# Graph-attention layer with residual and LayerNorm in direct Bass: five hand-synchronised engine programs, software-pipelined over 8 batches of 16 column tiles

A Trainium2 kernel in raw Bass, reviewed for correctness before it was run.

## The reference

~~~python
import numpy as np
import jax
import jax.numpy as jnp
def _softmax(x, axis=-1):
    return jax.nn.softmax(x, axis=axis)
def _gelu(x):
    return jax.nn.gelu(x, approximate=True)
def _silu(x):
    return jax.nn.silu(x)
def _sigmoid(x):
    return jax.nn.sigmoid(x)
def _layernorm(x, axis=-1, eps=1e-5):
    m = jnp.mean(x, axis=axis, keepdims=True)
    v = jnp.var(x, axis=axis, keepdims=True)
    return (x - m) / jnp.sqrt(v + eps)
def _scatter_add(tgt, idx, src, axis=0):
    return tgt.at[idx].add(src)
def _segment_sum(src, seg, n):
    return jax.ops.segment_sum(src, seg, n)
kernel_name = 'mk_adj_resnorm_d1_adj_512_8ec49c'
def setup_inputs(seed: int = 0):
    np.random.seed(seed)
    _w = jnp.asarray
    def _rec_inputs():
        import jax
        import jax.numpy as jnp
        _gk = jax.random.key(seed)
        x = -0.0002928 + 1 * jax.random.normal(jax.random.fold_in(_gk, 1), (8, 2048, 512), jnp.float32)
        _a = jax.random.bernoulli(jax.random.fold_in(_gk, 2), 0.00390625, (8, 2048, 2048))
        adj = _a.astype(jnp.int32)
        return x, adj
    x, adj = _rec_inputs()
    def _L0_gnn_setup():
        import jax, jax.numpy as jnp
        import numpy as np
        ALPHA = 0.2
        def _leaky(x):
            return jnp.where(x >= 0, x, ALPHA * x)
        key = jax.random.key(seed)
        k1, k2, k3, k4 = jax.random.split(key, 4)
        B, N, F_in, F_out = (4, 2048, 512, 512)
        h = jax.random.normal(k1, (B, N, F_in), dtype=jnp.float32)
        W = jax.random.normal(k2, (F_in, F_out), dtype=jnp.float32) * 0.05
        a = jax.random.normal(k3, (2 * F_out, 1), dtype=jnp.float32) * 0.05
        adj = jax.random.randint(k4, (B, N, N), 0, 2, dtype=jnp.int32)
        return {'h': h, 'W': W, 'a': a, 'adj': adj}
    _L0_gnn_all = _L0_gnn_setup()
    _L0_gnn_in = {k: v for k, v in _L0_gnn_all.items() if k in ('W', 'a', )}
    del _L0_gnn_all
    return {
        "x": x,
        "adj": adj,
        "L0_gnn_W": _L0_gnn_in["W"],
        "L0_gnn_a": _L0_gnn_in["a"],
    }
def reference(x, adj, L0_gnn_W, L0_gnn_a):
    import jax
    import jax.numpy as jnp
    def _L0_gnn_ref(h, W, a, adj):
        import jax, jax.numpy as jnp
        import numpy as np
        ALPHA = 0.2
        def _leaky(x):
            return jnp.where(x >= 0, x, ALPHA * x)
        F_out = W.shape[1]
        Wh = jnp.matmul(h, W)
        Wh_sg = jax.lax.stop_gradient(Wh)
        a1 = a[:F_out, 0]
        a2 = a[F_out:, 0]
        s_i = Wh_sg @ a1
        s_j = Wh_sg @ a2
        e = _leaky(s_i[:, :, None] + s_j[:, None, :])
        e = jnp.where(adj > 0, e, jnp.float32(-9000000000000000.0))
        attention = jax.nn.softmax(e, axis=1)
        h_prime = jnp.einsum('bij,bjf->bif', attention, Wh)
        return _leaky(h_prime)
    x = _layernorm(x + _L0_gnn_ref(x, L0_gnn_W, L0_gnn_a, adj), axis=-1)
    return x
_drawn_inputs = setup_inputs
def setup_inputs(seed=0):
    import zlib
    import numpy as np
    out = dict(_drawn_inputs(seed))
    spreads = {}
    factors = {}
    for name, (base, spread) in spreads.items():
        noise = np.random.default_rng([zlib.crc32(name.encode()), seed]).standard_normal(out[name].shape)
        drawn = base * np.exp(spread * noise) if base else spread * noise
        out[name] = jnp.asarray(drawn.astype(out[name].dtype))
    for name, factor in factors.items():
        out[name] = (out[name] * factor).astype(out[name].dtype)
    return out
~~~

## The kernel

A first version; none has passed the check yet.

The kernel computes attention transposed, with j on partitions and i on the free axis, so the softmax over axis 1 is a free-axis reduction and the probabilities feed the PE as stationary operands. Both matmul stages use scaled fp16 hi/lo splits to stay close to fp32. Mask loading, casting, transposing, scoring and splitting run 4 to 9 steps ahead of the output rows. One register loop covers batches 0 to 6, with a static prologue and final batch, and batch-scaled semaphore counts order every hand-over.

~~~python
import concourse.bass as bass
from concourse import mybir
from contextlib import ExitStack
def graph_attention_resnorm(nc, x, adj, w, a, out):
    f32, f16, bf16, i32 = mybir.dt.float32, mybir.dt.float16, mybir.dt.bfloat16, mybir.dt.int32
    ALU, ACT, AX = mybir.AluOpType, mybir.ActivationFunctionType, mybir.AxisListType
    P = 128
    B, N, D = x.shape
    KT = D // P
    STEPS = N // P
    GT = 4
    GROUPS = STEPS // GT
    IT = STEPS // GT
    PAIR = 2
    CHUNKS = 4
    CR = STEPS // CHUNKS
    CS = CHUNKS // PAIR
    XS = 2
    RING = 4
    ALPHA = 0.2
    EPS = 1e-5
    RISE = 1 / ALPHA - 1
    MASKED = -float(2 ** 53)
    SHIFT = 10.0
    TOP = float(2 ** 14)
    TINY = 1e-30
    CAST, TURN, RECT, SCORE, SPLIT = 8, 6, 6, 5, 4
    x_rows = x.rearrange("b (t p) d -> b t p d", p=P)
    out_rows = out.rearrange("b (t p) d -> b p t d", p=P)
    adj_rows = adj.rearrange("b (t p) j -> b p t j", p=P)
    w_rows = w.rearrange("(t p) f -> p t f", p=P)
    a_rows = a.rearrange("(s f) o -> s (f o)", s=2)
    ctx = ExitStack()
    with ctx:
        def sb(name, shape, dt=f32):
            return ctx.enter_context(nc.sbuf_tensor(name, shape, dt))
        def pb(name, shape, dt=f32):
            return ctx.enter_context(nc.psum_tensor(name, shape, dt))
        def sem(name):
            return ctx.enter_context(nc.semaphore(name))
        adj_sb = sb("adj_sb", [P, RING, CR, PAIR * P], i32)
        mask = sb("mask", [P, 2, STEPS, PAIR * P], bf16)
        score = sb("score", [P, 2, N])
        prob_hi = sb("prob_hi", [P, 2 * GT, N], f16)
        prob_lo = sb("prob_lo", [P, 2 * GT, N], f16)
        val_hi = sb("val_hi", [P, 2 * GT, D], f16)
        val_lo = sb("val_lo", [P, 2 * GT, D], f16)
        acc = sb("acc", [P, STEPS, D])
        x_sb = sb("x_sb", [P, 2, D])
        xstat = sb("xstat", [P, 2, D])
        xres = sb("xres", [P, 2, D])
        hrect = sb("hrect", [P, 2, D])
        xt_hi = sb("xt_hi", [P, 2, KT * P], f16)
        xt_lo = sb("xt_lo", [P, 2, KT * P], f16)
        w_hi = sb("w_hi", [P, KT, D], f16)
        w_lo = sb("w_lo", [P, KT, D], f16)
        wa = sb("wa", [P, 2, D])
        si = sb("si", [P, N])
        si_next = sb("si_next", [P, N])
        diag = sb("diag", [P, GT, P])
        ident = sb("ident", [P, P])
        ident_b = sb("ident_b", [P, P], bf16)
        ones = sb("ones", [P, P])
        junk_d = sb("junk_d", [P, 2, D], bf16)
        junk_a = sb("junk_a", [P, 2, D], bf16)
        s1 = sb("s1", [P, STEPS])
        s2_next = sb("s2_next", [P, STEPS])
        s2 = sb("s2", [P, STEPS])
        l1 = sb("l1", [P, STEPS])
        small = sb("small", [P, 16])
        l1max, xmax, xinv, xscale_next, unscale_next = (small[:, c:c + 1] for c in range(5))
        xscale, unscale_cur, unscale_neg, unscale_pos = (small[:, c:c + 1] for c in range(5, 9))
        wmax, wtop, winv, wscale, wunit = (small[:, c:c + 1] for c in range(9, 14))
        peak = sb("peak", [P, 2])
        negm = sb("negm", [P, 2])
        colsum = sb("colsum", [P, 2])
        inv = sb("inv", [P, 2])
        wacol = sb("wacol", [P, 2 * KT])
        bn = sb("bn", [P, IT, 6])
        mv = sb("mv", [P, IT, 2])
        vareps = sb("vareps", [P, IT])
        rstd = sb("rstd", [P, IT])
        half = sb("half", [P, IT])
        w_sb = acc[:, 0:KT, :]
        w_scaled = acc[:, KT:2 * KT, :]
        a_sb = acc[:, 2 * KT:2 * KT + 2, :]
        turned = pb("turned", [P, N], bf16)
        proj = pb("proj", [P, D])
        aux = pb("aux", [P, D])
        main = [pb(f"main{k}", [P, D]) for k in range(IT)]
        start_in = sem("start_in")
        adj_in = [sem(f"adj_in{k}") for k in range(RING)]
        x_in = [sem(f"x_in{k}") for k in range(2)]
        xstat_in = [sem(f"xstat_in{k}") for k in range(2)]
        xres_in = [sem(f"xres_in{k}") for k in range(2)]
        stored = [sem(f"stored{k}") for k in range(GT)]
        const_made = sem("const_made")
        setup_vec = sem("setup_vec")
        wa_part = sem("wa_part")
        setup_act = sem("setup_act")
        setup_pe = sem("setup_pe")
        cast_done = sem("cast_done")
        turn_done = sem("turn_done")
        score_done = sem("score_done")
        rect_done = sem("rect_done")
        leaky_done = sem("leaky_done")
        negm_done = sem("negm_done")
        exp_done = sem("exp_done")
        phi_done = sem("phi_done")
        plo_done = sem("plo_done")
        inv_done = sem("inv_done")
        xt_done = sem("xt_done")
        xhi_done = sem("xhi_done")
        xlo_done = sem("xlo_done")
        proj_done = sem("proj_done")
        vhi_done = sem("vhi_done")
        vlo_done = sem("vlo_done")
        main_done = sem("main_done")
        freed_act = sem("freed_act")
        freed_vec = sem("freed_vec")
        hrect_done = sem("hrect_done")
        hscaled_done = sem("hscaled_done")
        hleaky_done = sem("hleaky_done")
        resid_done = sem("resid_done")
        bn_part = sem("bn_part")
        bn_done = sem("bn_done")
        rstd_part = sem("rstd_part")
        rstd_done = sem("rstd_done")
        norm_done = sem("norm_done")
        sums_vec = sem("sums_vec")
        sums_act = sem("sums_act")
        diag_done = sem("diag_done")
        spread_done = sem("spread_done")
        spread_read = sem("spread_read")
        scale_part = sem("scale_part")
        scale_done = sem("scale_done")
        switched = sem("switched")
        unscale_done = sem("unscale_done")
        passed = sem("passed")
        block = ctx.enter_context(nc.Block())
        def wait(eng, s, b, per_batch, count):
            v = b * per_batch + count
            if not isinstance(v, int) or v > 0:
                eng.wait_ge(s, v)
        def part(eng):
            eng.sem_inc(passed, 1)
        def real(b, l, ahead):
            return not isinstance(b, int) or 0 <= STEPS * b + l + ahead < STEPS * B
        def run(eng, step):
            for l in range(STEPS - CAST - 1, STEPS):
                step(-1, l)
            with eng.Fori(0, B - 1) as b:
                for l in range(STEPS):
                    step(b, l)
            for l in range(STEPS):
                step(B - 1, l)
        def place(b, l):
            return b + l // STEPS, l % STEPS
        @block.sync
        def _(sp):
            sp.dma_start(w_sb, w_rows).then_inc(start_in, 16)
            sp.dma_start(a_sb, a_rows.rearrange("s (o f) -> o s f", o=1).to_broadcast([P, 2, D])).then_inc(start_in, 16)
            def load_stat(b, t):
                wait(sp, sums_vec, b, 2 * STEPS, 2 * (t - 1))
                part(sp)
                wait(sp, sums_act, b, STEPS, t - 1)
                part(sp)
                sp.dma_start(xstat[:, t % 2, :], x_rows[b, t, :, :]).then_inc(xstat_in[t % 2], 16)
            def step(b, l):
                if b != B - 1 if isinstance(b, int) else True:
                    if not isinstance(b, int) and l < STEPS // XS or (isinstance(b, int) and b >= 0 and l < STEPS // XS):
                        for t in range(XS * l, XS * l + XS):
                            load_stat(b + 1, t)
                if real(b, l, CAST + 1):
                    pb_, pt = place(b, l + CAST + 1)
                    for c in range(CS):
                        k = CS * pt + c
                        r, ck = pt // PAIR, CS * (pt % PAIR) + c
                        wait(sp, cast_done, pb_, CS * STEPS, k - RING + 1)
                        part(sp)
                        sp.dma_start(
                            adj_sb[:, k % RING, :, :],
                            adj_rows[pb_, :, CR * ck:CR * ck + CR, r * PAIR * P:(r + 1) * PAIR * P],
                        ).then_inc(adj_in[k % RING], 16)
                if real(b, l, TURN):
                    pb_, pt = place(b, l + TURN)
                    wait(sp, xt_done, pb_, STEPS, pt - 1)
                    part(sp)
                    sp.dma_start(x_sb[:, pt % 2, :], x_rows[pb_, pt, :, :]).then_inc(x_in[pt % 2], 16)
                if isinstance(b, int) and b < 0:
                    return
                if l >= STEPS - GT:
                    t = l - (STEPS - GT)
                    for it in range(IT * t, IT * t + IT):
                        wait(sp, resid_done, b, STEPS, max(it - 1, 0))
                        part(sp)
                        sp.dma_start(xres[:, it % 2, :], x_rows[b, it, :, :]).then_inc(xres_in[it % 2], 16)
                    if t:
                        store(b, t - 1)
                    if t == GT - 1:
                        store(b, t)
            def store(b, t):
                wait(sp, norm_done, b, STEPS, IT * t + IT)
                part(sp)
                sp.dma_start(out_rows[b, :, IT * t:IT * t + IT, :], acc[:, IT * t:IT * t + IT, :]).then_inc(stored[t], 16)
            for t in range(STEPS):
                load_stat(0, t)
            run(sp, step)
            for t in range(GT):
                sp.wait_ge(stored[t], 16 * B)
        @block.gpsimd
        def _(pool):
            nc.gpsimd.memset(ident[:, :], 0.0).then_inc(const_made, 1)
            nc.gpsimd.memset(ones[:, :], 1.0).then_inc(const_made, 1)
            nc.gpsimd.memset(half[:, :], -0.5).then_inc(const_made, 1)
            pool.wait_ge(const_made, 3)
            nc.gpsimd.affine_select(out=ident[:, :], in_=ident[:, :], compare_op=ALU.not_equal, fill=1.0,
                                    base=0, pattern=[[-1, P]], channel_multiplier=1).then_inc(const_made, 1)
            pool.wait_ge(const_made, 4)
            nc.gpsimd.tensor_copy(ident_b[:, :], ident[:, :]).then_inc(const_made, 1)
            def step(b, l):
                if real(b, l, CAST):
                    pb_, pt = place(b, l + CAST)
                    r = pt // PAIR
                    wait(pool, turn_done, pb_, STEPS, PAIR * (r - 1))
                    for c in range(CS):
                        k = CS * pt + c
                        ck = CS * (pt % PAIR) + c
                        wait(pool, adj_in[k % RING], pb_, 16 * CS * STEPS // RING, 16 * (k // RING + 1))
                        part(pool)
                        nc.gpsimd.tensor_scalar(mask[:, r % 2, CR * ck:CR * ck + CR, :], adj_sb[:, k % RING, :, :],
                                                0.0, MASKED, ALU.is_le, ALU.mult).then_inc(cast_done, 1)
                if real(b, l, RECT):
                    pb_, pt = place(b, l + RECT)
                    wait(pool, rect_done, pb_, STEPS, pt + 1)
                    nc.gpsimd.tensor_tensor(score[:, pt % 2, :], score[:, pt % 2, :], si[:, :], ALU.add).then_inc(leaky_done, 1)
                if isinstance(b, int) and b < 0:
                    return
                if l >= STEPS - GT:
                    t = l - (STEPS - GT)
                    if t:
                        deviations(b, t - 1)
                    for it in range(IT * t, IT * t + IT):
                        wait(pool, hscaled_done, b, STEPS, it + 1)
                        nc.gpsimd.tensor_tensor(acc[:, it, :], acc[:, it, :], hrect[:, it % 2, :], ALU.add).then_inc(hleaky_done, 1)
                        wait(pool, hleaky_done, b, STEPS, it + 1)
                        wait(pool, xres_in[it % 2], b, 16 * STEPS // 2, 16 * (it // 2 + 1))
                        nc.gpsimd.tensor_tensor(acc[:, it, :], acc[:, it, :], xres[:, it % 2, :], ALU.add).then_inc(resid_done, 1)
                    if t == GT - 1:
                        deviations(b, t)
            def deviations(b, t):
                wait(pool, bn_done, b, GT, t + 1)
                part(pool)
                nc.gpsimd.tensor_scalar(vareps[:, :], mv[:, :, 1], EPS, None, ALU.add).then_inc(rstd_part, 1)
                wait(pool, rstd_part, b, GT, t + 1)
                wait(pool, norm_done, b, STEPS, IT * t)
                nc.gpsimd.tensor_tensor(rstd[:, :], vareps[:, :], half[:, :], ALU.pow).then_inc(rstd_done, 1)
            run(pool, step)
        @block.scalar
        def _(act):
            act.wait_ge(setup_vec, 7)
            nc.scalar.activation(w_scaled, w_sb, ACT.Copy, scale=wscale).then_inc(setup_act, 1)
            act.wait_ge(setup_act, 1)
            nc.scalar.activation(w_hi[:, :, :], w_scaled, ACT.Copy).then_inc(setup_act, 1)
            for s in range(2):
                act.wait_ge(setup_pe, 2 + s)
                nc.scalar.activation(wa[:, s, :], aux[:, :], ACT.Copy).then_inc(setup_act, 1)
            def sum_tile(b, t):
                wait(act, xstat_in[t % 2], b, 16 * STEPS // 2, 16 * (t // 2 + 1))
                wait(act, sums_act, b, STEPS, t - 1)
                nc.scalar.activation(junk_a[:, t % 2, :], xstat[:, t % 2, :], ACT.Abs, accum_out=l1[:, t:t + 1]).then_inc(sums_act, 1)
            def diagonals(b, k):
                wait(act, sums_vec, b, 2 * STEPS, 2 * (GT * k + GT))
                for t in range(GT):
                    last = nc.scalar.activation(diag[:, t, :], ident[:, :], ACT.Copy, scale=s1[:, GT * k + t:GT * k + t + 1])
                last.then_inc(diag_done, 1)
            def take_spread(b, k):
                wait(act, spread_done, b, GROUPS + 1, k + 1)
                nc.scalar.activation(si_next[:, GT * P * k:GT * P * (k + 1)], aux[:, :], ACT.Copy).then_inc(spread_read, 1)
            def diagonal_of_max(b):
                wait(act, scale_part, b, 4, 1)
                nc.scalar.activation(diag[:, 0, :], ident[:, :], ACT.Copy, scale=l1max).then_inc(diag_done, 1)
            def rectify(b, l):
                pb_, pt = place(b, l + RECT)
                wait(act, plo_done, pb_, STEPS, pt - 1)
                wait(act, switched, pb_, 1, 1)
                nc.scalar.activation(score[:, pt % 2, :], si[:, :], ACT.Relu, bias=s2[:, pt:pt + 1],
                                     scale=RISE).then_inc(rect_done, 1)
            def exponential(b, l):
                pb_, pt = place(b, l + SCORE)
                q = pt % 2
                wait(act, score_done, pb_, STEPS, pt + 1)
                nc.scalar.activation(negm[:, q:q + 1], peak[:, q:q + 1], ACT.Copy, scale=-1.0, bias=SHIFT).then_inc(negm_done, 1)
                wait(act, negm_done, pb_, STEPS, pt + 1)
                wait(act, inv_done, pb_, STEPS, pt - 1)
                nc.scalar.activation(score[:, q, :], score[:, q, :], ACT.Exp, bias=negm[:, q:q + 1],
                                     accum_out=colsum[:, q:q + 1]).then_inc(exp_done, 1)
            def split_prob(b, l):
                pb_, pt = place(b, l + SPLIT)
                wait(act, exp_done, pb_, STEPS, pt + 1)
                wait(act, main_done, pb_, IT * STEPS, IT * GT * (pt // GT - 1))
                nc.scalar.activation(prob_hi[:, pt % (2 * GT), :], score[:, pt % 2, :], ACT.Copy).then_inc(phi_done, 1)
            def split_value(b, l):
                pb_, pt = place(b, l + SPLIT)
                wait(act, inv_done, pb_, STEPS, pt + 1)
                wait(act, proj_done, pb_, STEPS, pt + 1)
                nc.scalar.activation(val_hi[:, pt % (2 * GT), :], proj[:, :], ACT.Copy,
                                     scale=inv[:, pt % 2:pt % 2 + 1]).then_inc(vhi_done, 1)
            def split_x(b, l):
                pb_, pt = place(b, l + SCORE)
                wait(act, xt_done, pb_, STEPS, pt + 1)
                wait(act, proj_done, pb_, STEPS, pt - 1)
                nc.scalar.activation(xt_hi[:, pt % 2, :], aux[:, :], ACT.Copy, scale=xscale).then_inc(xhi_done, 1)
            def keep_first(b, it):
                wait(act, main_done, b, IT * STEPS, it + 1)
                wait(act, stored[it // IT], b, 16, 0)
                nc.scalar.activation(acc[:, it, :], main[it % IT][:, :], ACT.Copy).then_inc(freed_act, 1)
            def scale_rows(b, it):
                wait(act, freed_vec, b, (GROUPS - 1) * STEPS, IT + (GROUPS - 2) * STEPS + it + 1)
                wait(act, hleaky_done, b, STEPS, max(it - 1, 0))
                if it == 0:
                    wait(act, unscale_done, b, 1, 1)
                nc.scalar.activation(hrect[:, it % 2, :], acc[:, it, :], ACT.Relu, scale=unscale_pos).then_inc(hrect_done, 1)
                wait(act, hrect_done, b, STEPS, it + 1)
                nc.scalar.activation(acc[:, it, :], acc[:, it, :], ACT.Copy, scale=unscale_neg).then_inc(hscaled_done, 1)
            def step(b, l):
                before = isinstance(b, int) and b < 0
                follows = not isinstance(b, int) or 0 <= b < B - 1
                g, t = l // GT, l % GT
                def rows(k):
                    if before:
                        return
                    if g == 0:
                        keep_first(b, IT * t + k)
                    if g == GROUPS - 1:
                        scale_rows(b, IT * t + k)
                if real(b, l, SPLIT):
                    split_prob(b, l)
                rows(0)
                if real(b, l, SPLIT):
                    split_value(b, l)
                if real(b, l, SCORE):
                    exponential(b, l)
                rows(1)
                if follows and l < STEPS // XS:
                    for q in range(XS * l, XS * l + XS):
                        sum_tile(b + 1, q)
                if follows and l % 2 == 0 and 2 <= l <= 2 * GROUPS:
                    take_spread(b + 1, l // 2 - 1)
                if real(b, l, SCORE):
                    split_x(b, l)
                if real(b, l, RECT):
                    rectify(b, l)
                rows(2)
                if follows and l % 2 == 1 and l < 2 * GROUPS:
                    diagonals(b + 1, l // 2)
                if follows and l == 2 * GROUPS:
                    diagonal_of_max(b + 1)
                rows(3)
            for t in range(STEPS):
                sum_tile(0, t)
            for k in range(GROUPS):
                diagonals(0, k)
                take_spread(0, k)
            diagonal_of_max(0)
            run(act, step)
        @block.tensor
        def _(pe):
            def spread(n):
                return nc.tensor.matmul(aux[:, 0:n], ones[:, :], diag[:, 0:n // P, :], start=True, stop=True)
            pe.wait_ge(const_made, 5)
            pe.wait_ge(setup_vec, 2)
            spread(P).then_inc(setup_pe, 1)
            for s in range(2):
                pe.wait_ge(setup_vec, 8 + s)
                if s:
                    pe.wait_ge(setup_act, 2 + s)
                spread(KT * P).then_inc(setup_pe, 1)
            pe.wait_ge(setup_act, 4)
            def spread_sums(b, k):
                wait(pe, diag_done, b, GROUPS + 1, k + 1)
                spread(P if k == GROUPS else GT * P).then_inc(spread_done, 1)
            def turn_mask(b, l):
                pb_, pt = place(b, l + TURN)
                wait(pe, cast_done, pb_, CS * STEPS, CHUNKS * (pt // PAIR + 1))
                wait(pe, score_done, pb_, STEPS, pt)
                c = (pt % PAIR) * P
                for i in range(STEPS):
                    last = nc.tensor.transpose(turned[:, i * P:(i + 1) * P], mask[:, (pt // PAIR) % 2, i, c:c + P], ident_b[:, :])
                last.then_inc(turn_done, 1)
            def turn_x(b, l):
                pb_, pt = place(b, l + SCORE)
                wait(pe, x_in[pt % 2], pb_, 16 * STEPS // 2, 16 * (pt // 2 + 1))
                wait(pe, xlo_done, pb_, STEPS, pt)
                for k in range(KT):
                    last = nc.tensor.transpose(aux[:, k * P:(k + 1) * P], x_sb[:, pt % 2, k * P:(k + 1) * P], ident[:, :])
                last.then_inc(xt_done, 1)
            def project(b, l):
                pb_, pt = place(b, l + SPLIT)
                wait(pe, xlo_done, pb_, STEPS, pt + 1)
                wait(pe, vlo_done, pb_, STEPS, pt)
                terms = [(xt_hi, w_hi), (xt_hi, w_lo), (xt_lo, w_hi)]
                for k in range(KT):
                    for n, (l_, r_) in enumerate(terms):
                        last = nc.tensor.matmul(proj[:, :], l_[:, pt % 2, k * P:(k + 1) * P], r_[:, k, :],
                                                start=(k == 0 and n == 0), stop=(k == KT - 1 and n == 2))
                last.then_inc(proj_done, 1)
            def rows(b, l, k):
                g, t = l // GT, l % GT
                it = IT * t + k
                first = 2 * GT * 0 + GT * (g % 2)
                if g == 0 and t == 0:
                    wait(pe, freed_vec, b, (GROUPS - 1) * STEPS, k + 1)
                elif g == 0 or (g == 1 and t == 0):
                    wait(pe, freed_act, b, STEPS, IT * l + k - IT + 1)
                else:
                    wait(pe, freed_vec, b, (GROUPS - 1) * STEPS, IT + IT * l + k - IT + 1 - STEPS)
                for j in range(GT):
                    if it == 0:
                        wait(pe, plo_done, b, STEPS, GT * g + j + 1)
                        wait(pe, vlo_done, b, STEPS, GT * g + j + 1)
                    ph = prob_hi[:, first + j, it * P:(it + 1) * P]
                    pl = prob_lo[:, first + j, it * P:(it + 1) * P]
                    nc.tensor.matmul(main[k][:, :], ph, val_hi[:, first + j, :], start=(j == 0), stop=False)
                    nc.tensor.matmul(main[k][:, :], ph, val_lo[:, first + j, :], start=False, stop=False)
                    last = nc.tensor.matmul(main[k][:, :], pl, val_hi[:, first + j, :], start=False, stop=(j == GT - 1))
                last.then_inc(main_done, 1)
            def step(b, l):
                before = isinstance(b, int) and b < 0
                follows = not isinstance(b, int) or 0 <= b < B - 1
                if real(b, l, SPLIT):
                    project(b, l)
                if follows and l % 2 == 0 and 2 <= l <= 2 * GROUPS:
                    spread_sums(b + 1, l // 2 - 1)
                if not before:
                    rows(b, l, 0)
                if follows and l == 2 * GROUPS + 1:
                    spread_sums(b + 1, GROUPS)
                if real(b, l, TURN):
                    turn_mask(b, l)
                if not before:
                    rows(b, l, 1)
                if follows and l % 2 == 0 and 2 <= l <= 2 * GROUPS:
                    wait(pe, spread_read, b + 1, GROUPS + 1, l // 2)
                if follows and l == 2 * GROUPS + 1:
                    wait(pe, spread_read, b + 1, GROUPS + 1, GROUPS + 1)
                if real(b, l, SCORE):
                    turn_x(b, l)
                if not before:
                    rows(b, l, 2)
                    rows(b, l, 3)
            for k in range(GROUPS + 1):
                spread_sums(0, k)
                wait(pe, spread_read, 0, GROUPS + 1, k + 1)
            run(pe, step)
        @block.vector
        def _(dve):
            dve.sem_inc(freed_vec, IT)
            dve.wait_ge(start_in, 32)
            nc.vector.tensor_reduce(wmax, w_sb, AX.XY, ALU.max, apply_absolute_value=True).then_inc(setup_vec, 1)
            dve.wait_ge(const_made, 5)
            dve.wait_ge(setup_vec, 1)
            nc.vector.tensor_scalar(diag[:, 0, :], ident[:, :], wmax, None, ALU.mult).then_inc(setup_vec, 1)
            dve.wait_ge(setup_pe, 1)
            nc.vector.reduce_max(wtop, aux[:, 0:P], AX.X).then_inc(setup_vec, 1)
            dve.wait_ge(setup_vec, 3)
            nc.vector.tensor_scalar(wtop, wtop, TINY, None, ALU.max).then_inc(setup_vec, 1)
            dve.wait_ge(setup_vec, 4)
            nc.vector.tensor_scalar(wunit, wtop, 1.0 / TOP ** 2, None, ALU.mult).then_inc(setup_vec, 1)
            nc.vector.reciprocal(winv, wtop).then_inc(setup_vec, 1)
            dve.wait_ge(setup_vec, 6)
            nc.vector.tensor_scalar(wscale, winv, TOP, None, ALU.mult).then_inc(setup_vec, 1)
            for s in range(2):
                for k in range(KT):
                    wait(dve, wa_part, 0, 0, s * KT + k - 1)
                    nc.vector.tensor_tensor_reduce(
                        out=junk_d[:, k % 2, :], in0=w_sb[:, k, :], in1=a_sb[:, s, :], scale=1.0, scalar=0.0,
                        op0=ALU.mult, op1=ALU.add, accum_out=wacol[:, s * KT + k:s * KT + k + 1]).then_inc(wa_part, 1)
            dve.wait_ge(wa_part, 2 * KT)
            for s in range(2):
                if s:
                    dve.wait_ge(setup_pe, 2)
                for k in range(KT):
                    last = nc.vector.tensor_scalar(diag[:, k, :], ident[:, :], wacol[:, s * KT + k:s * KT + k + 1],
                                                   None, ALU.mult)
                last.then_inc(setup_vec, 1)
            dve.wait_ge(setup_act, 2)
            nc.vector.tensor_tensor(w_lo[:, :, :], w_scaled, w_hi[:, :, :], ALU.subtract).then_inc(setup_vec, 1)
            dve.wait_ge(setup_vec, 10)
            dve.wait_ge(setup_act, 4)
            def sum_tile(b, t):
                wait(dve, xstat_in[t % 2], b, 16 * STEPS // 2, 16 * (t // 2 + 1))
                for side, sums in enumerate((s1, s2_next)):
                    wait(dve, sums_vec, b, 2 * STEPS, 2 * t + side - 1 if t else 0)
                    nc.vector.tensor_tensor_reduce(
                        out=junk_d[:, side, :], in0=xstat[:, t % 2, :], in1=wa[:, side, :], scale=1.0, scalar=0.0,
                        op0=ALU.mult, op1=ALU.add, accum_out=sums[:, t:t + 1]).then_inc(sums_vec, 1)
            def largest_sum(b):
                wait(dve, sums_act, b, STEPS, STEPS)
                nc.vector.reduce_max(l1max, l1[:, :], AX.X).then_inc(scale_part, 1)
            def scales(b):
                wait(dve, spread_done, b, GROUPS + 1, GROUPS + 1)
                nc.vector.reduce_max(xmax, aux[:, 0:P], AX.X).then_inc(spread_read, 1)
                wait(dve, spread_read, b, GROUPS + 1, GROUPS + 1)
                nc.vector.tensor_scalar(xmax, xmax, TINY, None, ALU.max).then_inc(scale_part, 1)
                wait(dve, scale_part, b, 4, 2)
                nc.vector.reciprocal(xinv, xmax).then_inc(scale_part, 1)
                nc.vector.tensor_scalar(unscale_next, xmax, wunit, None, ALU.mult).then_inc(scale_part, 1)
                wait(dve, scale_part, b, 4, 4)
                nc.vector.tensor_scalar(xscale_next, xinv, TOP, None, ALU.mult).then_inc(scale_done, 1)
            def take_unscale(b):
                wait(dve, hscaled_done, b, STEPS, 0)
                nc.vector.tensor_scalar(unscale_neg, unscale_cur, ALPHA, None, ALU.mult)
                nc.vector.tensor_scalar(unscale_pos, unscale_cur, 1 - ALPHA, None, ALU.mult).then_inc(unscale_done, 1)
            def switch(b):
                wait(dve, leaky_done, b, STEPS, 0)
                wait(dve, xhi_done, b, STEPS, 0)
                wait(dve, xlo_done, b, STEPS, 0)
                wait(dve, unscale_done, b, 1, 0)
                wait(dve, scale_done, b, 1, 1)
                wait(dve, spread_read, b, GROUPS + 1, GROUPS + 1)
                nc.vector.tensor_copy(si[:, :], si_next[:, :])
                nc.vector.tensor_scalar(s2[:, :], s2_next[:, :], RISE, None, ALU.mult)
                nc.vector.tensor_copy(unscale_cur, unscale_next)
                nc.vector.tensor_copy(xscale, xscale_next).then_inc(switched, 1)
                wait(dve, switched, b, 1, 1)
            def mask_score(b, l):
                pb_, pt = place(b, l + SCORE)
                q = pt % 2
                wait(dve, turn_done, pb_, STEPS, pt + 1)
                wait(dve, leaky_done, pb_, STEPS, pt + 1)
                part(dve)
                nc.vector.tensor_tensor_reduce(
                    out=score[:, q, :], in0=turned[:, :], in1=score[:, q, :], scale=ALPHA, scalar=-3.0e38,
                    op0=ALU.add, op1=ALU.max, accum_out=peak[:, q:q + 1]).then_inc(score_done, 1)
            def low_prob(b, l):
                pb_, pt = place(b, l + SPLIT)
                wait(dve, phi_done, pb_, STEPS, pt + 1)
                nc.vector.tensor_tensor(prob_lo[:, pt % (2 * GT), :], score[:, pt % 2, :], prob_hi[:, pt % (2 * GT), :],
                                        ALU.subtract).then_inc(plo_done, 1)
            def invert(b, l):
                pb_, pt = place(b, l + SPLIT)
                wait(dve, exp_done, pb_, STEPS, pt + 1)
                wait(dve, vlo_done, pb_, STEPS, pt - 1)
                nc.vector.reciprocal(inv[:, pt % 2:pt % 2 + 1], colsum[:, pt % 2:pt % 2 + 1]).then_inc(inv_done, 1)
            def low_value(b, l):
                pb_, pt = place(b, l + SPLIT)
                wait(dve, vhi_done, pb_, STEPS, pt + 1)
                nc.vector.scalar_tensor_tensor(
                    out=val_lo[:, pt % (2 * GT), :], in0=proj[:, :], scalar=inv[:, pt % 2:pt % 2 + 1],
                    in1=val_hi[:, pt % (2 * GT), :], op0=ALU.mult, op1=ALU.subtract).then_inc(vlo_done, 1)
            def low_x(b, l):
                pb_, pt = place(b, l + SCORE)
                wait(dve, xhi_done, pb_, STEPS, pt + 1)
                nc.vector.scalar_tensor_tensor(
                    out=xt_lo[:, pt % 2, :], in0=aux[:, :], scalar=xscale, in1=xt_hi[:, pt % 2, :],
                    op0=ALU.mult, op1=ALU.subtract).then_inc(xlo_done, 1)
            def add_rows(b, l, k):
                g, t = l // GT, l % GT
                it = IT * t + k
                wait(dve, main_done, b, IT * STEPS, IT * l + k + 1)
                if g == 1:
                    wait(dve, freed_act, b, STEPS, it + 1)
                else:
                    wait(dve, freed_vec, b, (GROUPS - 1) * STEPS, IT + (g - 2) * STEPS + it + 1)
                nc.vector.tensor_tensor(acc[:, it, :], main[k][:, :], acc[:, it, :], ALU.add).then_inc(freed_vec, 1)
            def moments(b, t):
                for k in range(IT):
                    wait(dve, resid_done, b, STEPS, IT * t + k + 1)
                    wait(dve, bn_done, b, GT, t)
                    nc.vector.bn_stats(bn[:, k, :], acc[:, IT * t + k, :]).then_inc(bn_part, 1)
                wait(dve, bn_part, b, STEPS, IT * t + IT)
                wait(dve, rstd_part, b, GT, t)
                part(dve)
                for k in range(IT):
                    last = nc.vector.bn_aggr(mv[:, k, :], bn[:, k, :])
                last.then_inc(bn_done, 1)
            def normalise(b, t):
                wait(dve, rstd_done, b, GT, t + 1)
                for k in range(IT):
                    it = IT * t + k
                    nc.vector.tensor_scalar(acc[:, it, :], acc[:, it, :], mv[:, k, 0:1], rstd[:, k:k + 1],
                                            ALU.subtract, ALU.mult).then_inc(norm_done, 1)
            def step(b, l):
                before = isinstance(b, int) and b < 0
                follows = not isinstance(b, int) or 0 <= b < B - 1
                g, t = l // GT, l % GT
                def rows(k):
                    if not before and g > 0:
                        add_rows(b, l, k)
                if real(b, l, SCORE):
                    mask_score(b, l)
                rows(0)
                if real(b, l, SPLIT):
                    invert(b, l)
                    low_prob(b, l)
                    low_value(b, l)
                rows(1)
                if follows and l < STEPS // XS:
                    for q in range(XS * l, XS * l + XS):
                        sum_tile(b + 1, q)
                    if l == STEPS // XS - 1:
                        largest_sum(b + 1)
                if follows and l == 2 * GROUPS + 1:
                    scales(b + 1)
                if real(b, l, SCORE):
                    low_x(b, l)
                if l == STEPS - RECT and not before:
                    take_unscale(b)
                if l == STEPS - RECT and real(b, l, RECT):
                    switch(b + 1)
                rows(2)
                last_group = not before and g == GROUPS - 1
                if last_group and t:
                    moments(b, t - 1)
                rows(3)
                if last_group and t:
                    normalise(b, t - 1)
                if last_group and t == GT - 1:
                    moments(b, t)
                    normalise(b, t)
            for t in range(STEPS):
                sum_tile(0, t)
            largest_sum(0)
            scales(0)
            run(dve, step)
_INS = ["x", "adj", "L0_gnn_W", "L0_gnn_a"]
def kernel(**inputs):
    import numpy as np
    import concourse.bacc as bacc
    from concourse.bass_utils import run_bass_kernel_spmd
    nc = bacc.Bacc("TRN2", target_bir_lowering=False, num_devices=1,
                   dynamic_dma_scratch_size=1024)
    arrays, args = {}, []
    for name in _INS:
        v = np.ascontiguousarray(inputs[name])
        arrays[f"in_{name}"] = v
        args.append(nc.dram_tensor(f"in_{name}", v.shape, mybir.dt.from_np(v.dtype), kind="ExternalInput").ap())
    shape = inputs["x"].shape
    args.append(nc.dram_tensor("out_y", shape, mybir.dt.float32, kind="ExternalOutput").ap())
    graph_attention_resnorm(nc, *args)
    r = run_bass_kernel_spmd(nc, [arrays], core_ids=[0])
    return r.results[0]["out_y"]
~~~

## The check

The check is the build for the chip, then a run in the instruction-level simulator with its race detector on. The run must end, and the outputs must be finite and agree with the reference within bounds. The ways it can end:

A. it passes
B. a data race: two accesses to the same memory (SBUF, PSUM or DRAM) that nothing orders, a PSUM bank conflict among them
C. a semaphore race: a wait that different increments can meet, or an increment or clear that is not ordered with a wait and can change what the wait sees
D. deadlock or hang: instructions wait on each other for ever, whether the build finds the cycle, the simulator stops, or the run times out
E. NaN or inf turns up in an output or on the way
F. wrong values: finite, but they differ from the reference by more than the check allows
G. a read of memory that was never written or still holds another tile's data, or an access out of bounds
H. the build refuses the kernel: no space, an operand or instruction that the hardware rules do not allow, or a check of the builder such as low-precision accumulation
I. the chip stops the program with an error

## The review, before the run

**Loop bounds and wait values.** `Fori(0, B - 1)` covers batches 0 to 6 and a static pass covers batch 7. A register wait with `pt - 1` could go negative only where `pt == 0`. There `place` has already moved to `b + 1`, so the value is at least 15. Static non-positive waits are skipped.

**main banks.** `freed_vec` starts at 4 and gains 48 per batch. At l=0 PE waits for `48b+k+1`. The add for (b-1, 15, k) brings the count to 4+48(b-1)+44+k+1, the same number. The `freed_act` formula at l=1..4 and the later `freed_vec` formula also name (l-1, k) exactly.

**prob/val ring (8 slots).** `IT * GT * (pt // GT - 1)` means every group up to `pt//4 - 2` is finished. The low halves follow through `phi_done` and `vhi_done`.

**aux, the most shared bank.** It holds spread results and x transposes. Before a spread, `project` has waited for `xlo_done` of the tile turned in the previous step. Before `turn_x`, PE waits for `spread_read`. DVE's `low_x` follows `xhi_done`, so ACT and DVE never read the bank together. The Trainium skill ("PSUM — Partial Sum Buffer") counts even two concurrent reads as a collision. `proj` and `turned` alternate in the same way. PSUM use is 2+1+1+4 = 8 banks.

**score, peak, colsum, inv.** `rectify` waits for `plo_done` of tile pt-2. The new `peak` write is ordered behind the old `negm` read through `rect_done` and `leaky_done`. `colsum` and `inv` wait for `inv_done` and `vlo_done`.

**Batch switch.** `switch` waits for all leaky, xhi and xlo work of the old batch and for its own `scale_done`. `s2_next` is covered transitively: `sums_vec` 32, then `diag_done`, `spread_done` and DVE's wait. ACT does not overwrite `si_next` until it has seen `switched`.

**mask and adj rings.** `turn_done >= 2(r-1)` frees pair r-2. A ring DMA waits for the cast of k-4, so only one transfer is in flight per semaphore.

**acc.** The setup views `w_sb`, `w_scaled` and `a_sb` are last read before `w_lo` completes, and `keep_first` is downstream of that. In later batches it waits for `stored[it // IT]` at 16b.

**Semaphores with two writers.** `spread_read` takes four increments from ACT and one from DVE. PE's waits between spreads fix their order. `passed` has several writers and no waiter.

**Deadlock.** The tightest chain is l=13..15. ACT `rows(2)` needs `hleaky_done`. Pool reaches that after `deviations`, which needs DVE `moments`, which needs `add_rows(l, 2)`. That add needs PE but not ACT `rows(2)`. The final `moments(b, 3)` needs ACT `rows(3)`, which needs an add DVE has already issued. At l=10, ACT has issued `split_x` before `rectify` waits for `switched`. SP issues adj and x loads before blocking on stores. No cycle was found.

**Same-engine hazards.** RAW pairs such as `negm`, `vareps`, `xmax` and `bn` have their own waits. `mv` reuse is behind `bn_part`.

**Numerics.** Omitting s_j outside the ReLU cancels in the softmax. A fully masked column (about five expected) becomes a constant -0.2·2^53, giving exp(0)=1 everywhere and the uniform 1/2048 of the reference. Normal probabilities peak at e^10 ≈ 22026, below the fp16 maximum. The L1 scale bounds values to 2^28/22026 ≈ 12200 when colsum is at least e^10. A fully masked column has colsum 2048 and a loose bound of 131072, but real values are a few thousand.

**Space.** Tensors total about 221,000 bytes per partition. The Trainium skill ("SBUF — State Buffer") gives 224 KiB active, and the scratch is cut to 1024 bytes, leaving roughly 7 KB.

**Least trust.** No ordering line is weak; what remains is builder acceptance. The doubtful forms are `ALU.pow` as a Pool `tensor_tensor`, the 3-D `diag` operand against a 2-D `aux` output, `tensor_tensor_reduce` with a bf16 `junk_d` beside an fp32 `accum_out`, and many register-valued waits per engine.

Chances: A 0.63, B 0.08, C 0.03, D 0.05, E 0.03, F 0.05, G 0.02, H 0.10, I 0.01.

Forecast: A

## The result

The version passed the check.

## Why

One run is shown, and it passed. Everything below about which line carries which hand-over comes from reading the code. Every slip is not run.

**main banks.** `dve.sem_inc(freed_vec, IT)` puts 4 on the semaphore, and each batch adds 48, from 16 steps less the 4 of group 0, at 4 rows each. At l=0 PE waits for `48b+k+1`. The add at (b-1, l=15, k) brings the count to 4+48(b-1)+44+k+1, which is the same number.

Without the opening 4 the program would deadlock. PE's first `rows` at b=0, l=0 waits for `freed_vec` 1. DVE's first add comes later, at l=4, and waits for `main_done` 17.

**aux.** Spreads and x transposes share this bank. `project` waits `xlo_done` at `pt + 1` before a later spread, and that tile was transposed one step earlier. After each spread, PE waits on `spread_read` before `turn_x`. ACT reads first and DVE second because `low_x` waits `xhi_done`. Dropping that wait would let both engines read one bank at once.

**w_lo.** `project` has no direct wait on it. Its `xlo_done` wait covers it, because DVE passes `dve.wait_ge(setup_vec, 10)` before any `low_x`, and the tenth increment is the `w_lo` subtraction. PE's `spread_read` waits before `run(pe, step)` cover it too, because DVE's first sums come after the same `setup_vec` wait. Moving that subtraction after the first `low_x` would expose an unordered read.

**score and the prob/val ring.** Slot `pt % 2` is rewritten by `rectify` after `plo_done` reaches `pt - 1`, which means tile pt-2 has been read by its last user. The eight prob slots are rewritten after `IT * GT * (pt // GT - 1)` main rows, so group `pt//4 - 2` is finished. Asking for one group fewer would let ACT overwrite stationary operands still in use.

**mv.** It has two readers. DVE's own `normalise` precedes the next `bn_aggr` in its queue, and the `bn_part` wait follows it. Pool's read in `deviations` is covered twice: by `wait(dve, rstd_part, b, GT, t)`, and by the `rstd_done` wait in the preceding `normalise`, because Pool raises `rstd_done` after its own wait on `rstd_part`. Without the first line the order would still hold through the second.

**Batch switch.** `switch` holds `si`, `s2` and `xscale` until the old batch's `leaky_done`, `xhi_done` and `xlo_done` are complete. It sits at l=10, after `low_x` of tile 15. ACT's `rectify` for the new tile 0 comes after its `split_x` of that tile 15, so the wait on `switched` closes no cycle.

**Numerics.** The omitted 0.2·s_j is constant along the softmax axis and cancels. Adding a small score to -2^53 in fp32 returns -2^53, so a fully masked column is constant and gives exp(0)=1 in every entry. Ordinary columns peak at e^10, about 22026. A `SHIFT` of 12 would give about 162755, above the fp16 maximum of 65504, so `prob_hi` could not hold it.

**Space.** The tensors need about 221,000 of 229,376 bytes per partition. With 16 KiB of scratch only about 208 KiB would remain, so `dynamic_dma_scratch_size=1024` matters by these figures.

**Not settled.** The pass does not show which waits are redundant, how close the error came to its bound, or whether other inputs stay inside the fp16 range. For a fully masked column the guaranteed bound is 131072, and only the actual data can keep the values below the fp16 maximum; that they are a few thousand is the review's estimate.

## On a chip

The pass leaves open whether the chip's activation results keep the error within bounds: the Trainium skill ("ScalarE: Activation LUTs") reports `exp` off by up to 165 ULP as measured on trn2. How the simulator evaluates `Exp`, and how fast the kernel runs, is shown by nothing above; a chip run is not run.

## The review in hindsight

The forecast was right. The steps that decided it were the ones done with numbers: matching the `freed_vec` count across the batch boundary, following `aux` through `xlo_done`, `spread_read` and `xhi_done`, and walking l=13 to 15 engine by engine for a cycle. Placing the remaining doubt on builder acceptance was reasonable, and the pass closes it for `ALU.pow`, the 3-D `diag` operand and the bf16 `junk_d`.

Two places were thinner than they read. "`mv` reuse is behind `bn_part`" holds, but it does not say how Pool's read of `mv[:, :, 1]` is ordered. The chain is the `rstd_done` wait of the preceding `normalise`, which DVE passes before the `bn_stats` that raise `bn_part`; `wait(dve, rstd_part, b, GT, t)` in `moments` orders the same read directly.

The review also did not close `w_lo` as an operand of `project`. It treated `w_lo` only as the last reader of the setup views. The order exists, but only indirectly: through DVE's program order together with `xlo_done`, or with the `spread_read` waits before PE's main run. Neither gap changed the forecast.

## What to carry to other kernels

In a hand-synchronised pipeline with batch-scaled waits, work out each wait at the batch boundary and match it to the exact increment that satisfies it, including any opening credit.
For a buffer with readers on two engines, name the ordering of each reader; a wait that covers one need not cover the other, unless a chain through another wait carries it.
Where an operand has no direct wait, trace the chain through another engine's program order before calling it a race or calling it safe.
For narrow-float splits, separate the bound the scaling guarantees from the range the present data happen to keep.
